# A change to a kernel

A Trainium2 kernel in raw Bass. Each change is traced through the code before it is run; then its result is given, and at the end why.

## The inputs

From the reference program:

~~~python
kernel_name = 'mk_xattn_seq_d1_seqx_r2_9019f8'
~~~

The reference program's inputs, by name, type and shape:

~~~text
x: float32 [8, 1024, 1024]
ctx_2048: float32 [8, 64, 1024]
mask_BxS2_bf1: bool [8, 64]
L0_xattn_Wq: float32 [1024, 1024]
L0_xattn_Wk: float32 [1024, 1024]
L0_xattn_Wv: float32 [1024, 1024]
L0_xattn_Wo: float32 [1024, 1024]
L0_xattn_ln_gamma: float32 [1024]
L0_xattn_ln_beta: float32 [1024]
L0_xattn_gate: float32 [1]
~~~

## The kernel

This version passes the check below.

~~~python
from contextlib import ExitStack
import concourse.bass as bass
from concourse import mybir
ALU = mybir.AluOpType
ACT = mybir.ActivationFunctionType
AX = mybir.AxisListType
F32 = mybir.dt.float32
F32R = mybir.dt.float32r
U8 = mybir.dt.uint8
P = 128
EPS = 1e-5
HEAD = 64
def xattn_kernel(nc, x, x_t, ctx_x, mask, wq_t, wk_t, wv_t, wo_t, gamma, beta, gate, out):
    rows, D = x.shape
    B, S = mask.shape
    T = rows // B
    TB = 512
    NBLK = T // TB
    NC = D // P
    UNITS = NBLK * NC
    TILES = T // P
    TPB = TB // P
    CT = B * S // P
    G = NC // 2
    GROUPS = TPB * 2
    WSLOTS = 4
    SCORES_LAG, TRANSPOSE_LAG, VALUES_LAG, STORE_LAG = 1, 2, 3, 4
    assert NBLK == 2 and NC == 8 and CT == 4 and B * S == TB
    k_scr = nc.dram_tensor("k_scratch", [P, NC, B * S], F32, kind="Internal").ap()
    vhi_scr = nc.dram_tensor("v_hi_scratch", [B * S, D], F32, kind="Internal").ap()
    vlo_scr = nc.dram_tensor("v_lo_scratch", [B * S, D], F32, kind="Internal").ap()
    ot_scr = nc.dram_tensor("o_t_scratch", [B * D, T], F32, kind="Internal").ap()
    with ExitStack() as ctx:
        def sb(name, shape, dt=F32):
            return ctx.enter_context(nc.sbuf_tensor(name, shape, dt))
        def sem(name):
            return ctx.enter_context(nc.semaphore(name))
        def sems(name, n):
            return [sem(f"{name}{i}") for i in range(n)]
        banks = ctx.enter_context(nc.psum_tensor("banks", [P, 8, 512], F32))
        w_hi = sb("w_hi", [P, NC, D], F32R)
        w_lo = sb("w_lo", [P, NC, D], F32R)
        act_in = sb("act_in", [P, NC, TB])
        act_hi = sb("act_hi", [P, 2, NC, TB], F32R)
        act_lo = sb("act_lo", [P, 2, NC, TB], F32R)
        w_stage = sb("w_stage", [P, WSLOTS, D])
        k_diag = sb("k_diag", [P, NC, P])
        v_diag_hi = sb("v_diag_hi", [P, NC, P], F32R)
        v_diag_lo = sb("v_diag_lo", [P, NC, P], F32R)
        q_t = sb("q_t", [P, 2, TB])
        probs = sb("probs", [P, 4, TB])
        p_hi = sb("p_hi", [P, 2, TB], F32R)
        p_lo = sb("p_lo", [P, 2, TB], F32R)
        o_t = sb("o_t", [P, 2, TB])
        ident = sb("ident", [P, P])
        mask_u8 = sb("mask_u8", [P, B, S], U8)
        mask_bias = sb("mask_bias", [P, B, S])
        gamma_s = sb("gamma_s", [P, NC])
        beta_s = sb("beta_s", [P, NC])
        gate_s = sb("gate_s", [P, 1])
        tanh_gate = sb("tanh_gate", [P, 1])
        neg_half = sb("neg_half", [P, 1])
        stats = sb("stats", [P, CT, 2, 6])
        mean_var = sb("mean_var", [P, CT, 2])
        var_eps = sb("var_eps", [P, CT])
        rstd = sb("rstd", [P, CT])
        neg_max = sb("neg_max", [P, 2, GROUPS])
        row_sum = sb("row_sum", [P, 2, GROUPS])
        row_rec = sb("row_rec", [P, 2, GROUPS])
        ctx_n = act_in[:].rearrange("p c t -> p (c t)").rearrange("p (i d) -> p i d", i=CT)
        a_hi, a_lo = act_hi[:, 1], act_lo[:, 1]
        ring_hi = act_hi[:, 0].rearrange("p c t -> p (c t)").rearrange("p (s d) -> p s d", s=WSLOTS)
        ring_lo = act_lo[:, 0].rearrange("p c t -> p (c t)").rearrange("p (s d) -> p s d", s=WSLOTS)
        stage_slots = w_stage[:].rearrange("p s (h t) -> p (s h) t", h=2)
        v_out_hi = [stage_slots[:, i, :] for i in range(2 * CT)]
        v_out_lo = [probs[:, i, :] for i in range(4)] + [o_t[:, i, :] for i in range(2)] + \
                   [p_hi[:, i, :].bitcast(F32) for i in range(2)]
        res = [probs[:, 0:2, :], probs[:, 2:4, :], q_t[:, :, :], o_t[:, :, :]]
        consts_in = sem("consts_in")
        ident_zero = sem("ident_zero")
        ident_made = sem("ident_made")
        diag_zeroed = sem("diag_zeroed")
        mask_step = sem("mask_step")
        gate_ready = sem("gate_ready")
        ctx_in = sems("ctx_in", CT)
        stats_made = sem("stats_made")
        mean_made = sem("mean_made")
        var_added = sem("var_added")
        rstd_made = sem("rstd_made")
        normed = sem("normed")
        a_transposed = sem("a_transposed")
        a_scaled = sem("a_scaled")
        a_hi_made = sem("a_hi_made")
        a_lo_made = sem("a_lo_made")
        w_in = sems("w_in", WSLOTS)
        w_hi_made = sem("w_hi_made")
        kv_lo_made = sem("kv_lo_made")
        qo_lo_made = sem("qo_lo_made")
        k_done = sem("k_done")
        wv_used = sem("wv_used")
        k_copied = sem("k_copied")
        k_stored = sems("k_stored", 4)
        v_hi_copied = sem("v_hi_copied")
        v_lo_copied = sem("v_lo_copied")
        v_stored = sem("v_stored")
        k_in = sems("k_in", G)
        v_in = sems("v_in", G)
        act_loaded = sems("act_loaded", NC)
        act_hi_made = sem("act_hi_made")
        act_lo_made = sem("act_lo_made")
        q_done = sem("q_done")
        q_copied = sem("q_copied")
        scores_done = sem("scores_done")
        masked = sem("masked")
        max_done = sem("max_done")
        shifted = sem("shifted")
        exp_done = sem("exp_done")
        sum_done = sem("sum_done")
        rec_done = sem("rec_done")
        probs_done = sem("probs_done")
        p_transposed = sem("p_transposed")
        p_hi_made = sem("p_hi_made")
        p_lo_made = sem("p_lo_made")
        o_done = sem("o_done")
        o_copied = sem("o_copied")
        o_stored = sems("o_stored", 2)
        res_in = sems("res_in", 4)
        out_done = sem("out_done")
        out_added = sem("out_added")
        out_stored = sems("out_stored", 4)
        def wait(eng, s, value):
            if not isinstance(value, int) or value > 0:
                eng.wait_ge(s, value)
        def steps(b, lags):
            for j in range(UNITS):
                for stage, lag in lags:
                    ju = j - lag
                    if ju >= 0:
                        stage(b, ju)
                    elif not isinstance(b, int) or b > 0:
                        stage(b - 1, ju + UNITS)
        def last_steps(lags):
            for j in range(max(lag for _, lag in lags)):
                for stage, lag in lags:
                    if j < lag:
                        stage(B - 1, j - lag + UNITS)
        def all_batches(eng, lags):
            steps(0, lags)
            with eng.Fori(1, B - 1) as b:
                steps(b, lags)
            steps(B - 1, lags)
            last_steps(lags)
        def weight_chunk(w):
            c = w % NC
            return (wk_t, wv_t, wq_t, wo_t)[w // NC][c * P:(c + 1) * P, :]
        def split_target(w):
            if NC <= w < 2 * NC:
                return ring_hi[:, w % WSLOTS, :], ring_lo[:, w % WSLOTS, :]
            return w_hi[:, w % NC, :], w_lo[:, w % NC, :]
        block = ctx.enter_context(nc.Block())
        @block.sync
        def _(sp):
            def load_weight(w):
                if w - WSLOTS >= 2 * NC:
                    sp.wait_ge(qo_lo_made, w - WSLOTS - 2 * NC + 1)
                else:
                    wait(sp, kv_lo_made, w - WSLOTS + 1)
                sp.dma_start(w_stage[:, w % WSLOTS, :], weight_chunk(w)).then_inc(w_in[w % WSLOTS], 16)
            def load_act(b, blk, c, src):
                sp.dma_start(act_in[:, c, :], src[bass.ds(b * D + c * P, P), blk * TB:(blk + 1) * TB]
                             ).then_inc(act_loaded[c], 16)
            def load_k(b, q):
                for h in range(2):
                    r = slice(h * HEAD, (h + 1) * HEAD)
                    sp.dma_start(k_diag[r, 2 * q:2 * q + 2, r],
                                 k_scr[r, 2 * q:2 * q + 2, bass.ds(b * S, S)]).then_inc(k_in[q], 16)
            def load_v(b, q):
                for h in range(2):
                    r = slice(h * HEAD, (h + 1) * HEAD)
                    for diag, scr in ((v_diag_hi, vhi_scr), (v_diag_lo, vlo_scr)):
                        src = scr[bass.ds(b * S, S), 2 * q * P:(2 * q + 2) * P].rearrange(
                            "s (g e) -> s g e", g=2)[:, :, r]
                        sp.dma_start(diag[r, 2 * q:2 * q + 2, r].bitcast(F32), src).then_inc(v_in[q], 16)
            for i in range(CT):
                sp.dma_start(ctx_n[:, i, :], ctx_x[i * P:(i + 1) * P, :]).then_inc(ctx_in[i], 16)
            sp.dma_start(gamma_s[:], gamma).then_inc(consts_in, 16)
            sp.dma_start(beta_s[:], beta).then_inc(consts_in, 16)
            sp.dma_start(gate_s[:], gate.partition_broadcast(P)).then_inc(consts_in, 16)
            sp.dma_start(mask_u8[:], mask.partition_broadcast(P)).then_inc(consts_in, 16)
            for w in range(13):
                load_weight(w)
            for p in range(NC):
                sp.wait_ge(k_copied, p + 1)
                sp.dma_start(k_scr[:, p, :], probs[:, p % 4, :]).then_inc(k_stored[p % 4], 16)
            sp.wait_ge(a_transposed, NC)
            for c in range(NC):
                load_act(0, 0, c, x_t)
            for w in range(13, 24):
                load_weight(w)
            for s in k_stored:
                sp.wait_ge(s, 32)
            sp.wait_ge(diag_zeroed, 3)
            for q in range(G):
                load_k(0, q)
            for c in range(NC):
                sp.wait_ge(act_lo_made, c + 1)
                load_act(0, 1, c, x_t)
            for i in range(2 * CT):
                sp.wait_ge(v_lo_copied, i + 1)
                r, cols = slice(i // 2 * P, (i // 2 + 1) * P), slice(i % 2 * 512, (i % 2 + 1) * 512)
                sp.dma_start(vhi_scr[r, cols], v_out_hi[i]).then_inc(v_stored, 16)
                sp.dma_start(vlo_scr[r, cols], v_out_lo[i]).then_inc(v_stored, 16)
            sp.wait_ge(v_stored, 64 * CT)
            for q in range(G):
                load_v(0, q)
            for w in range(24, 24 + WSLOTS):
                load_weight(w)
            def store_o(b, j):
                u = b * UNITS + j
                sp.wait_ge(o_copied, u + 1)
                sp.dma_start(ot_scr[bass.ds(b * D + j % NC * P, P), j // NC * TB:(j // NC + 1) * TB],
                             o_t[:, j % 2, :]).then_inc(o_stored[j % 2], 16)
            def load_next_kv(b, j):
                if j < NC or j % 2 == 0 or (isinstance(b, int) and b == B - 1):
                    return
                sp.wait_ge(o_done, b * UNITS + j + 1)
                load_k(b + 1, (j - NC) // 2)
                load_v(b + 1, (j - NC) // 2)
            def load_block_after_next(b, j):
                blk, c = j // NC, j % NC
                sp.wait_ge(act_lo_made, (b * NBLK + blk + 1) * NC + c + 1)
                if isinstance(b, int) and b == B - 1:
                    sp.wait_ge(o_stored[c % 2], 16 * ((blk * NC + c) // 2 + 1))
                    load_act(0, blk, c, ot_scr)
                else:
                    load_act(b + 1, blk, c, x_t)
            all_batches(sp, [(load_block_after_next, 0), (store_o, STORE_LAG), (load_next_kv, STORE_LAG)])
            for w in range(24 + WSLOTS, 32):
                load_weight(w)
            for s in o_stored:
                sp.wait_ge(s, 16 * B * UNITS // 2)
            def load_res(b, j):
                v = b * TILES + j
                if isinstance(b, int) and b == 0 and j < 4:
                    sp.wait_ge(p_transposed, B * UNITS)
                else:
                    sp.wait_ge(out_stored[j % 4], 16 * (b * (TILES // 4) + j // 4))
                sp.dma_start(res[j % 4], x[bass.ds(v * P, P), :].rearrange("p (a n) -> p a n", a=2)
                             ).then_inc(res_in[j % 4], 16)
            def load_out_block(b, j):
                blk = j // TPB
                if isinstance(b, int) and b == B - 1:
                    return
                for c in (2 * (j % TPB), 2 * (j % TPB) + 1):
                    sp.wait_ge(act_lo_made, ((B + b) * NBLK + blk + 1) * NC + c + 1)
                    load_act(b + 1, blk, c, ot_scr)
            def store_out(b, j):
                v = b * TILES + j
                sp.wait_ge(out_added, v + 1)
                sp.dma_start(out[bass.ds(v * P, P), :].rearrange("p (a n) -> p a n", a=2), res[j % 4]
                             ).then_inc(out_stored[j % 4], 16)
            def out_batch(b):
                last = isinstance(b, int) and b == B - 1
                for j in range(TILES):
                    if j + 2 < TILES:
                        load_res(b, j + 2)
                    elif not last:
                        load_res(b + 1, j + 2 - TILES)
                    load_out_block(b, j)
                    store_out(b, j)
            load_res(0, 0)
            load_res(0, 1)
            out_batch(0)
            with sp.Fori(1, B - 1) as b:
                out_batch(b)
            out_batch(B - 1)
            for s in out_stored:
                sp.wait_ge(s, 16 * B * TILES // 4)
        @block.gpsimd
        def _(pool):
            nc.gpsimd.memset(ident[:], 0.0).then_inc(ident_zero, 1)
            pool.wait_ge(ident_zero, 1)
            nc.gpsimd.affine_select(out=ident[:], in_=ident[:], compare_op=ALU.not_equal, fill=1.0, base=0,
                                    pattern=[[-1, P]], channel_multiplier=1).then_inc(ident_made, 1)
            nc.gpsimd.memset(neg_half[:], -0.5).then_inc(ident_zero, 1)
            pool.wait_ge(ident_zero, 2)
            for i in range(CT):
                pool.wait_ge(var_added, i + 1)
                nc.gpsimd.tensor_tensor(rstd[:, i:i + 1], var_eps[:, i:i + 1], neg_half[:], ALU.pow
                                        ).then_inc(rstd_made, 1)
            for w in range(2 * NC):
                if w == NC:
                    nc.gpsimd.memset(k_diag[:], 0.0).then_inc(diag_zeroed, 1)
                    nc.gpsimd.memset(v_diag_hi[:].bitcast(F32), 0.0).then_inc(diag_zeroed, 1)
                    nc.gpsimd.memset(v_diag_lo[:].bitcast(F32), 0.0).then_inc(diag_zeroed, 1)
                hi, lo = split_target(w)
                pool.wait_ge(w_hi_made, w + 1)
                nc.gpsimd.tensor_tensor(lo, w_stage[:, w % WSLOTS, :], hi.bitcast(F32), ALU.subtract
                                        ).then_inc(kv_lo_made, 1)
            def split_lo(n, par, c):
                pool.wait_ge(act_hi_made, n * NC + c + 1)
                nc.gpsimd.tensor_tensor(act_lo[:, par, c, :], act_in[:, c, :], act_hi[:, par, c, :].bitcast(F32),
                                        ALU.subtract).then_inc(act_lo_made, 1)
            for c in range(NC):
                split_lo(0, 0, c)
            def normalise(b, j):
                u = b * UNITS + j
                pr = probs[:, j % 4, :].rearrange("p (g s) -> p g s", s=S)
                rec = row_rec[:, j % 2, :].unsqueeze(2).to_broadcast([P, GROUPS, S])
                pool.wait_ge(rec_done, u + 1)
                nc.gpsimd.tensor_tensor(pr, pr, rec, ALU.mult).then_inc(probs_done, 1)
            def split_next(b, j):
                split_lo(b * NBLK + j // NC + 1, (j // NC + 1) % 2, j % NC)
            all_batches(pool, [(split_next, 0), (normalise, TRANSPOSE_LAG)])
            def out_batch(b):
                for j in range(TILES):
                    blk = j // TPB
                    if isinstance(b, int) and b == B - 1 and blk == 1:
                        continue
                    for c in (2 * (j % TPB), 2 * (j % TPB) + 1):
                        split_lo((B + b) * NBLK + blk + 1, (blk + 1) % 2, c)
            with pool.Fori(0, B - 1) as b:
                out_batch(b)
            out_batch(B - 1)
        @block.scalar
        def _(act):
            def split_weight_hi(w):
                act.wait_ge(w_in[w % WSLOTS], 16 * (w // WSLOTS + 1))
                if NC + WSLOTS <= w < 2 * NC:
                    act.wait_ge(wv_used, w - NC - WSLOTS + 1)
                elif w == 2 * NC:
                    act.wait_ge(k_done, 2)
                nc.scalar.copy(split_target(w)[0], w_stage[:, w % WSLOTS, :]).then_inc(w_hi_made, 1)
            def split_hi(n, par, c):
                nc.scalar.copy(act_hi[:, par, c, :], act_in[:, c, :]).then_inc(act_hi_made, 1)
            for w in range(WSLOTS):
                split_weight_hi(w)
            act.wait_ge(consts_in, 64)
            nc.scalar.activation(tanh_gate[:], gate_s[:], ACT.Tanh).then_inc(gate_ready, 1)
            for c in range(NC):
                act.wait_ge(a_scaled, c + 1)
                nc.scalar.copy(a_hi[:, c, :], q_t[:, c % 2, :]).then_inc(a_hi_made, 1)
                if c < NC - WSLOTS:
                    split_weight_hi(WSLOTS + c)
            def copy_k(half):
                act.wait_ge(k_done, half + 1)
                for p in range(4 * half, 4 * half + 4):
                    if p >= 4:
                        act.wait_ge(k_stored[p % 4], 16)
                    nc.scalar.mul(probs[:, p % 4, :], banks[:, p, :], HEAD ** -0.5).then_inc(k_copied, 1)
            copy_k(0)
            for w in range(NC, NC + WSLOTS):
                split_weight_hi(w)
            copy_k(1)
            for w in range(NC + WSLOTS, 3 * NC):
                split_weight_hi(w)
            for c in range(NC):
                act.wait_ge(act_loaded[c], 16)
                act.wait_ge(wv_used, 5 + c // 2)
                split_hi(0, 0, c)
            act.wait_ge(wv_used, NC)
            act.wait_ge(qo_lo_made, NC)
            for i in range(2 * CT):
                nc.scalar.copy(v_out_hi[i].bitcast(F32R), banks[:, i, :]).then_inc(v_hi_copied, 1)
            def copy_q(b, j):
                u = b * UNITS + j
                act.wait_ge(q_done, u + 1)
                wait(act, scores_done, u - 1)
                nc.scalar.copy(q_t[:, j % 2, :], banks[:, j % 2, :]).then_inc(q_copied, 1)
            def split_next(b, j):
                n = b * NBLK + j // NC
                act.wait_ge(act_loaded[j % NC], 16 * (n + 2))
                if j % NC == 0:
                    if isinstance(b, int) and b == 0 and j == 0:
                        act.wait_ge(wv_used, NC)
                    else:
                        act.wait_ge(q_done, n * NC)
                split_hi(n + 1, (j // NC + 1) % 2, j % NC)
            def exponential(b, j):
                u = b * UNITS + j
                act.wait_ge(shifted, u + 1)
                nc.scalar.activation(probs[:, j % 4, :], probs[:, j % 4, :], ACT.Exp).then_inc(exp_done, 1)
            def split_p_hi(b, j):
                u = b * UNITS + j
                act.wait_ge(p_transposed, u + 1)
                wait(act, o_done, u - 1)
                if isinstance(b, int) and b == 0 and j == 0:
                    act.wait_ge(v_stored, 64 * CT)
                nc.scalar.copy(p_hi[:, j % 2, :], banks[:, 4 + j % 2, :]).then_inc(p_hi_made, 1)
            def copy_o(b, j):
                u = b * UNITS + j
                act.wait_ge(o_done, u + 1)
                wait(act, o_stored[j % 2], b * (16 * UNITS // 2) + 16 * (j // 2))
                nc.scalar.copy(o_t[:, j % 2, :], banks[:, 6 + j % 2, :]).then_inc(o_copied, 1)
            all_batches(act, [(copy_q, 1), (split_p_hi, VALUES_LAG), (split_next, 0),
                              (copy_o, STORE_LAG), (exponential, SCORES_LAG)])
            act.wait_ge(q_done, B * UNITS)
            for w in range(24, 32):
                split_weight_hi(w)
            def out_batch(b):
                for j in range(TILES):
                    blk = j // TPB
                    if isinstance(b, int) and b == B - 1 and blk == 1:
                        continue
                    n = (B + b) * NBLK + blk
                    for c in (2 * (j % TPB), 2 * (j % TPB) + 1):
                        act.wait_ge(act_loaded[c], 16 * (n + 2))
                        if c == 0:
                            if isinstance(b, int) and b == 0 and j == 0:
                                act.wait_ge(q_done, B * UNITS)
                            else:
                                act.wait_ge(out_done, (b * NBLK + blk) * TPB)
                        split_hi(n + 1, (blk + 1) % 2, c)
            out_batch(0)
            with act.Fori(1, B - 1) as b:
                out_batch(b)
            out_batch(B - 1)
        @block.vector
        def _(dve):
            def normalise_context(i):
                dve.wait_ge(rstd_made, i + 1)
                nc.vector.tensor_scalar(ctx_n[:, i, :], ctx_n[:, i, :], mean_var[:, i, 0:1], rstd[:, i:i + 1],
                                        ALU.subtract, ALU.mult).then_inc(normed, 1)
            for i in range(CT):
                dve.wait_ge(ctx_in[i], 16)
                for h in range(2):
                    nc.vector.bn_stats(stats[:, i, h, :], ctx_n[:, i, h * 512:(h + 1) * 512]).then_inc(stats_made, 1)
                dve.wait_ge(stats_made, 2 * i + 2)
                nc.vector.bn_aggr(mean_var[:, i, :], stats[:, i, :, :]).then_inc(mean_made, 1)
                dve.wait_ge(mean_made, i + 1)
                nc.vector.tensor_scalar(var_eps[:, i:i + 1], mean_var[:, i, 1:2], EPS, None, ALU.add
                                        ).then_inc(var_added, 1)
                if i > 0:
                    normalise_context(i - 1)
            normalise_context(CT - 1)
            def split_weight_lo(w):
                hi, lo = split_target(w)
                dve.wait_ge(w_hi_made, w + 1)
                nc.vector.tensor_tensor(lo, w_stage[:, w % WSLOTS, :], hi.bitcast(F32), ALU.subtract
                                        ).then_inc(qo_lo_made, 1)
            dve.wait_ge(consts_in, 64)
            for c in range(NC):
                dve.wait_ge(a_transposed, c + 1)
                if c >= 2:
                    dve.wait_ge(a_lo_made, c - 1)
                nc.vector.tensor_scalar(q_t[:, c % 2, :], banks[:, 4 + c % 4, :], gamma_s[:, c:c + 1], beta_s[:, c:c + 1],
                                        ALU.mult, ALU.add).then_inc(a_scaled, 1)
                dve.wait_ge(a_hi_made, c + 1)
                nc.vector.tensor_tensor(a_lo[:, c, :], q_t[:, c % 2, :], a_hi[:, c, :].bitcast(F32), ALU.subtract
                                        ).then_inc(a_lo_made, 1)
            bias_flat, mask_flat = mask_bias[:], mask_u8[:]
            nc.vector.tensor_scalar(bias_flat, mask_flat, -1.0, 3e38, ALU.add, ALU.mult).then_inc(mask_step, 1)
            dve.wait_ge(mask_step, 1)
            nc.vector.tensor_scalar(bias_flat, bias_flat, 3e38, None, ALU.mult).then_inc(mask_step, 1)
            for w in range(2 * NC, 3 * NC):
                split_weight_lo(w)
            for s in k_stored:
                dve.wait_ge(s, 32)
            for i in range(2 * CT):
                dve.wait_ge(v_hi_copied, i + 1)
                nc.vector.tensor_tensor(v_out_lo[i].bitcast(F32R), banks[:, i, :], v_out_hi[i],
                                        ALU.subtract).then_inc(v_lo_copied, 1)
            def split_p_lo(b, j):
                u = b * UNITS + j
                dve.wait_ge(p_hi_made, u + 1)
                nc.vector.tensor_tensor(p_lo[:, j % 2, :], banks[:, 4 + j % 2, :], p_hi[:, j % 2, :].bitcast(F32),
                                        ALU.subtract).then_inc(p_lo_made, 1)
            def grouped(j):
                return probs[:, j % 4, :].rearrange("p (g s) -> p g s", s=S)
            def sum_rows(b, j):
                u = b * UNITS + j
                dve.wait_ge(exp_done, u + 1)
                nc.vector.reduce_sum(row_sum[:, j % 2, :], grouped(j), AX.X).then_inc(sum_done, 1)
            def invert_sums(b, j):
                u = b * UNITS + j
                dve.wait_ge(sum_done, u + 1)
                wait(dve, probs_done, u - 1)
                nc.vector.reciprocal(row_rec[:, j % 2, :], row_sum[:, j % 2, :]).then_inc(rec_done, 1)
            def mask_scores(b, j):
                u = b * UNITS + j
                dve.wait_ge(scores_done, u + 1)
                wait(dve, p_transposed, u - 3)
                if isinstance(b, int) and b == 0 and j == 0:
                    dve.wait_ge(v_stored, 64 * CT)
                bias = mask_bias[:, bass.ds(b, 1), :].to_broadcast([P, GROUPS, S])
                scores = banks[:, 2 + j % 2, :].rearrange("p (g s) -> p g s", s=S)
                nc.vector.tensor_tensor(grouped(j), scores, bias, ALU.add).then_inc(masked, 1)
            def row_max(b, j):
                u = b * UNITS + j
                dve.wait_ge(masked, u + 1)
                nc.vector.tensor_reduce(neg_max[:, j % 2, :], grouped(j), AX.X, ALU.max, negate=True
                                        ).then_inc(max_done, 1)
            def shift(b, j):
                u = b * UNITS + j
                dve.wait_ge(max_done, u + 1)
                top = neg_max[:, j % 2, :].unsqueeze(2).to_broadcast([P, GROUPS, S])
                nc.vector.tensor_tensor(grouped(j), grouped(j), top, ALU.add).then_inc(shifted, 1)
            all_batches(dve, [(sum_rows, TRANSPOSE_LAG), (split_p_lo, VALUES_LAG), (invert_sums, TRANSPOSE_LAG),
                              (mask_scores, SCORES_LAG), (row_max, SCORES_LAG), (shift, SCORES_LAG)])
            for w in range(24, 32):
                split_weight_lo(w)
            def out_batch(b):
                for j in range(TILES):
                    v = b * TILES + j
                    if isinstance(b, int) and b == 0 and j == 0:
                        dve.wait_ge(gate_ready, 1)
                    dve.wait_ge(out_done, v + 1)
                    dve.wait_ge(res_in[j % 4], 16 * (b * (TILES // 4) + j // 4 + 1))
                    k = 2 * (j % 4)
                    nc.vector.scalar_tensor_tensor(out=res[j % 4], in0=banks[:, k:k + 2, :], scalar=tanh_gate[:, 0:1],
                                                   in1=res[j % 4], op0=ALU.mult, op1=ALU.add).then_inc(out_added, 1)
            out_batch(0)
            with dve.Fori(1, B - 1) as b:
                out_batch(b)
            out_batch(B - 1)
        @block.tensor
        def _(pe):
            def product(to, w_parts, m_parts, first, last):
                (wh, wl), (mh, ml) = w_parts, m_parts
                pe.matmul(to, wl, mh, start=first, stop=False)
                pe.matmul(to, wh, ml, start=False, stop=False)
                return pe.matmul(to, wh, mh, start=False, stop=last)
            pe.wait_ge(ident_made, 1)
            def transpose_context(c):
                if c >= 4:
                    pe.wait_ge(a_scaled, c - 3)
                for i in range(CT):
                    if c == 0:
                        pe.wait_ge(normed, i + 1)
                    t = pe.transpose(banks[:, 4 + c % 4, i * P:(i + 1) * P], ctx_n[:, i, c * P:(c + 1) * P], ident[:])
                t.then_inc(a_transposed, 1)
            def k_chunk(half, c):
                if half == 0:
                    pe.wait_ge(kv_lo_made, c + 1)
                    pe.wait_ge(a_lo_made, c + 1)
                for p in range(4 * half, 4 * half + 4):
                    cols = slice(p * P, (p + 1) * P)
                    m = product(banks[:, p, :], (w_hi[:, c, cols], w_lo[:, c, cols]),
                                (a_hi[:, c, :], a_lo[:, c, :]), c == 0, c == NC - 1)
                if c == NC - 1:
                    m.then_inc(k_done, 1)
            for c in range(4):
                transpose_context(c)
            for c in range(NC):
                k_chunk(0, c)
                if c < 4:
                    transpose_context(4 + c)
            for c in range(NC):
                k_chunk(1, c)
            for c in range(NC):
                w = NC + c
                pe.wait_ge(kv_lo_made, w + 1)
                for i in range(2 * CT):
                    if c == 0:
                        pe.wait_ge(k_copied, i + 1)
                    rows_, cols = slice(i // 2 * P, (i // 2 + 1) * P), slice(i % 2 * 512, (i % 2 + 1) * 512)
                    m = product(banks[:, i, :], (a_hi[:, c, rows_], a_lo[:, c, rows_]),
                                (ring_hi[:, w % WSLOTS, cols], ring_lo[:, w % WSLOTS, cols]), c == 0, c == NC - 1)
                m.then_inc(wv_used, 1)
            def q_part(b, j, chunks):
                u, blk, p = b * UNITS + j, j // NC, j % NC
                n = b * NBLK + blk
                if 0 in chunks:
                    wait(pe, q_copied, u - 1)
                    if isinstance(b, int) and b == 0 and j < 2:
                        pe.wait_ge(v_lo_copied, j + 1)
                    if isinstance(b, int) and b == 0 and j == 0:
                        pe.wait_ge(qo_lo_made, NC)
                for c in chunks:
                    if p == 0:
                        pe.wait_ge(act_lo_made, n * NC + c + 1)
                    cols = slice(p * P, (p + 1) * P)
                    m = product(banks[:, j % 2, :], (w_hi[:, c, cols], w_lo[:, c, cols]),
                                (act_hi[:, blk, c, :], act_lo[:, blk, c, :]), c == 0, c == NC - 1)
                if NC - 1 in chunks:
                    m.then_inc(q_done, 1)
            def q_first(b, j):
                q_part(b, j, range(0, NC // 2))
            def q_second(b, j):
                q_part(b, j, range(NC // 2, NC))
            def scores(b, j):
                u, p = b * UNITS + j, j % NC
                pe.wait_ge(q_copied, u + 1)
                wait(pe, masked, u - 1)
                if isinstance(b, int) and b == 0 and j < 2:
                    pe.wait_ge(v_lo_copied, 3 + j)
                if j < NC and p % 2 == 0:
                    pe.wait_ge(k_in[p // 2], 32 * b + 32)
                for t in range(TPB):
                    cols = slice(t * P, (t + 1) * P)
                    m = pe.matmul(banks[:, 2 + j % 2, cols], q_t[:, j % 2, cols], k_diag[:, p, :],
                                  start=True, stop=True)
                m.then_inc(scores_done, 1)
            def transpose_p(b, j):
                u = b * UNITS + j
                pe.wait_ge(probs_done, u + 1)
                wait(pe, p_lo_made, u - 1)
                if isinstance(b, int) and b == 0 and j < 2:
                    pe.wait_ge(v_lo_copied, 5 + j)
                for t in range(TPB):
                    cols = slice(t * P, (t + 1) * P)
                    m = pe.transpose(banks[:, 4 + j % 2, cols], probs[:, j % 4, cols], ident[:])
                m.then_inc(p_transposed, 1)
            def values(b, j):
                u, p = b * UNITS + j, j % NC
                pe.wait_ge(p_lo_made, u + 1)
                wait(pe, o_copied, u - 1)
                if isinstance(b, int) and b == 0 and j < 2:
                    pe.wait_ge(v_lo_copied, 7 + j)
                if j < NC and p % 2 == 0:
                    pe.wait_ge(v_in[p // 2], 64 * b + 64)
                product(banks[:, 6 + j % 2, :], (v_diag_hi[:, p, :], v_diag_lo[:, p, :]),
                        (p_hi[:, j % 2, :], p_lo[:, j % 2, :]), True, True).then_inc(o_done, 1)
            all_batches(pe, [(q_first, 0), (scores, SCORES_LAG), (values, VALUES_LAG), (q_second, 0),
                             (transpose_p, TRANSPOSE_LAG)])
            def out_batch(b):
                for j in range(TILES):
                    v, blk, t = b * TILES + j, j // TPB, j % TPB
                    n = (B + b) * NBLK + blk
                    first = isinstance(b, int) and b == 0 and j == 0
                    wait(pe, out_added, v - 3)
                    if first:
                        pe.wait_ge(o_copied, B * UNITS)
                    for c in range(NC):
                        if t == 0:
                            pe.wait_ge(act_lo_made, n * NC + c + 1)
                        if first:
                            pe.wait_ge(qo_lo_made, NC + c + 1)
                        rows_ = slice(t * P, (t + 1) * P)
                        for h in range(2):
                            cols = slice(h * 512, (h + 1) * 512)
                            m = product(banks[:, 2 * (j % 4) + h, :],
                                        (act_hi[:, blk, c, rows_], act_lo[:, blk, c, rows_]),
                                        (w_hi[:, c, cols], w_lo[:, c, cols]), c == 0, c == NC - 1)
                    m.then_inc(out_done, 1)
            out_batch(0)
            with pe.Fori(1, B - 1) as b:
                out_batch(b)
            out_batch(B - 1)
def kernel(x, ctx_2048, mask_BxS2_bf1, L0_xattn_Wq, L0_xattn_Wk, L0_xattn_Wv, L0_xattn_Wo,
           L0_xattn_ln_gamma, L0_xattn_ln_beta, L0_xattn_gate):
    import numpy as np
    import concourse.bacc as bacc
    from concourse.bass_utils import run_bass_kernel_spmd
    x = np.asarray(x)
    b, t, d = x.shape
    def laid(a):
        return np.ascontiguousarray(a)
    arrays = {
        "x": laid(x.reshape(b * t, d)),
        "x_t": laid(x.transpose(0, 2, 1).reshape(b * d, t)),
        "ctx_x": laid(np.asarray(ctx_2048).reshape(-1, d)),
        "mask": laid(np.asarray(mask_BxS2_bf1)),
        "wq_t": laid(np.asarray(L0_xattn_Wq).T),
        "wk_t": laid(np.asarray(L0_xattn_Wk).T),
        "wv_t": laid(np.asarray(L0_xattn_Wv).T),
        "wo_t": laid(np.asarray(L0_xattn_Wo).T),
        "gamma": laid(np.asarray(L0_xattn_ln_gamma).reshape(-1, P).T),
        "beta": laid(np.asarray(L0_xattn_ln_beta).reshape(-1, P).T),
        "gate": laid(np.asarray(L0_xattn_gate)),
    }
    nc = bacc.Bacc("TRN2", target_bir_lowering=False, num_devices=1)
    args = [nc.dram_tensor(name, a.shape, mybir.dt.from_np(a.dtype), kind="ExternalInput").ap()
            for name, a in arrays.items()]
    out = nc.dram_tensor("out", (b * t, d), F32, kind="ExternalOutput").ap()
    xattn_kernel(nc, *args, out)
    r = run_bass_kernel_spmd(nc, [arrays], core_ids=[0])
    return r.results[0]["out"].reshape(b, t, d)
~~~

## The check

Each version is built for the chip and then run in the instruction-level simulator with its race detector on. The run must end, and the outputs must be finite and agree with the reference within bounds. A version can fail by a data race, a semaphore race, a deadlock, NaN or inf, wrong values, a read of memory that it has not written, or a refusal by the build. The simulator fills memory that was never written with NaN and refuses most reads of bytes that still belong to an earlier tile.

## Change 1, to the kernel above

~~~diff
--- before.py
+++ after.py
@@ -102,7 +102,7 @@
         k_stored = sems("k_stored", 4)
         v_hi_copied = sem("v_hi_copied")
         v_lo_copied = sem("v_lo_copied")
-        v_stored = sem("v_stored")
+        v_stored = sems("v_stored", 8)
         k_in = sems("k_in", G)
         v_in = sems("v_in", G)
         act_loaded = sems("act_loaded", NC)
@@ -139,17 +139,17 @@
                         stage(b, ju)
                     elif not isinstance(b, int) or b > 0:
                         stage(b - 1, ju + UNITS)
-        def last_steps(lags):
+        def all_batches(eng, lags, between=lambda j: None):
+            steps(0, lags)
+            with eng.Fori(1, B - 1) as b:
+                steps(b, lags)
+            steps(B - 1, lags)
             for j in range(max(lag for _, lag in lags)):
                 for stage, lag in lags:
                     if j < lag:
                         stage(B - 1, j - lag + UNITS)
-        def all_batches(eng, lags):
-            steps(0, lags)
-            with eng.Fori(1, B - 1) as b:
-                steps(b, lags)
-            steps(B - 1, lags)
-            last_steps(lags)
+                between(j)
+        WO_CHUNKS = {0: range(0, 3), 1: range(3, 6), 2: range(6, NC)}
         def weight_chunk(w):
             c = w % NC
             return (wk_t, wv_t, wq_t, wo_t)[w // NC][c * P:(c + 1) * P, :]
@@ -202,15 +202,19 @@
             sp.wait_ge(diag_zeroed, 3)
             for q in range(G):
                 load_k(0, q)
-            for c in range(NC):
-                sp.wait_ge(act_lo_made, c + 1)
-                load_act(0, 1, c, x_t)
+            def load_second_block(chunks):
+                for c in chunks:
+                    sp.wait_ge(act_lo_made, c + 1)
+                    load_act(0, 1, c, x_t)
+            load_second_block(range(0, NC // 2))
             for i in range(2 * CT):
                 sp.wait_ge(v_lo_copied, i + 1)
                 r, cols = slice(i // 2 * P, (i // 2 + 1) * P), slice(i % 2 * 512, (i % 2 + 1) * 512)
-                sp.dma_start(vhi_scr[r, cols], v_out_hi[i]).then_inc(v_stored, 16)
-                sp.dma_start(vlo_scr[r, cols], v_out_lo[i]).then_inc(v_stored, 16)
-            sp.wait_ge(v_stored, 64 * CT)
+                sp.dma_start(vhi_scr[r, cols], v_out_hi[i]).then_inc(v_stored[i], 16)
+                sp.dma_start(vlo_scr[r, cols], v_out_lo[i]).then_inc(v_stored[i], 16)
+            load_second_block(range(NC // 2, NC))
+            for s in v_stored:
+                sp.wait_ge(s, 32)
             for q in range(G):
                 load_v(0, q)
             for w in range(24, 24 + WSLOTS):
@@ -234,9 +238,8 @@
                     load_act(0, blk, c, ot_scr)
                 else:
                     load_act(b + 1, blk, c, x_t)
-            all_batches(sp, [(load_block_after_next, 0), (store_o, STORE_LAG), (load_next_kv, STORE_LAG)])
-            for w in range(24 + WSLOTS, 32):
-                load_weight(w)
+            all_batches(sp, [(load_block_after_next, 0), (store_o, STORE_LAG), (load_next_kv, STORE_LAG)],
+                        lambda j: load_weight(24 + WSLOTS + j))
             for s in o_stored:
                 sp.wait_ge(s, 16 * B * UNITS // 2)
             def load_res(b, j):
@@ -354,14 +357,20 @@
             copy_k(1)
             for w in range(NC + WSLOTS, 3 * NC):
                 split_weight_hi(w)
-            for c in range(NC):
-                act.wait_ge(act_loaded[c], 16)
-                act.wait_ge(wv_used, 5 + c // 2)
-                split_hi(0, 0, c)
+            def split_first_block(chunks):
+                for c in chunks:
+                    act.wait_ge(act_loaded[c], 16)
+                    act.wait_ge(wv_used, 5 + c // 2)
+                    split_hi(0, 0, c)
+            def copy_v_hi(banks_):
+                for i in banks_:
+                    nc.scalar.copy(v_out_hi[i].bitcast(F32R), banks[:, i, :]).then_inc(v_hi_copied, 1)
+            split_first_block(range(0, NC - 2))
             act.wait_ge(wv_used, NC)
             act.wait_ge(qo_lo_made, NC)
-            for i in range(2 * CT):
-                nc.scalar.copy(v_out_hi[i].bitcast(F32R), banks[:, i, :]).then_inc(v_hi_copied, 1)
+            copy_v_hi(range(0, 1))
+            split_first_block(range(NC - 2, NC))
+            copy_v_hi(range(1, 2 * CT))
             def copy_q(b, j):
                 u = b * UNITS + j
                 act.wait_ge(q_done, u + 1)
@@ -384,19 +393,22 @@
                 u = b * UNITS + j
                 act.wait_ge(p_transposed, u + 1)
                 wait(act, o_done, u - 1)
-                if isinstance(b, int) and b == 0 and j == 0:
-                    act.wait_ge(v_stored, 64 * CT)
+                if isinstance(b, int) and b == 0 and j < 2:
+                    act.wait_ge(v_stored[6 + j], 32)
                 nc.scalar.copy(p_hi[:, j % 2, :], banks[:, 4 + j % 2, :]).then_inc(p_hi_made, 1)
             def copy_o(b, j):
                 u = b * UNITS + j
                 act.wait_ge(o_done, u + 1)
                 wait(act, o_stored[j % 2], b * (16 * UNITS // 2) + 16 * (j // 2))
+                if isinstance(b, int) and b == 0 and j < 2:
+                    act.wait_ge(v_stored[4 + j], 32)
                 nc.scalar.copy(o_t[:, j % 2, :], banks[:, 6 + j % 2, :]).then_inc(o_copied, 1)
+            def split_wo_hi(j):
+                act.wait_ge(q_done, B * UNITS)
+                for c in WO_CHUNKS.get(j, ()):
+                    split_weight_hi(3 * NC + c)
             all_batches(act, [(copy_q, 1), (split_p_hi, VALUES_LAG), (split_next, 0),
-                              (copy_o, STORE_LAG), (exponential, SCORES_LAG)])
-            act.wait_ge(q_done, B * UNITS)
-            for w in range(24, 32):
-                split_weight_hi(w)
+                              (copy_o, STORE_LAG), (exponential, SCORES_LAG)], split_wo_hi)
             def out_batch(b):
                 for j in range(TILES):
                     blk = j // TPB
@@ -480,8 +492,8 @@
                 u = b * UNITS + j
                 dve.wait_ge(scores_done, u + 1)
                 wait(dve, p_transposed, u - 3)
-                if isinstance(b, int) and b == 0 and j == 0:
-                    dve.wait_ge(v_stored, 64 * CT)
+                if isinstance(b, int) and b == 0 and j < 4:
+                    dve.wait_ge(v_stored[j], 32)
                 bias = mask_bias[:, bass.ds(b, 1), :].to_broadcast([P, GROUPS, S])
                 scores = banks[:, 2 + j % 2, :].rearrange("p (g s) -> p g s", s=S)
                 nc.vector.tensor_tensor(grouped(j), scores, bias, ALU.add).then_inc(masked, 1)
@@ -496,9 +508,8 @@
                 top = neg_max[:, j % 2, :].unsqueeze(2).to_broadcast([P, GROUPS, S])
                 nc.vector.tensor_tensor(grouped(j), grouped(j), top, ALU.add).then_inc(shifted, 1)
             all_batches(dve, [(sum_rows, TRANSPOSE_LAG), (split_p_lo, VALUES_LAG), (invert_sums, TRANSPOSE_LAG),
-                              (mask_scores, SCORES_LAG), (row_max, SCORES_LAG), (shift, SCORES_LAG)])
-            for w in range(24, 32):
-                split_weight_lo(w)
+                              (mask_scores, SCORES_LAG), (row_max, SCORES_LAG), (shift, SCORES_LAG)],
+                        lambda j: [split_weight_lo(3 * NC + c) for c in WO_CHUNKS[j]])
             def out_batch(b):
                 for j in range(TILES):
                     v = b * TILES + j
@@ -611,28 +622,33 @@
                     pe.wait_ge(v_in[p // 2], 64 * b + 64)
                 product(banks[:, 6 + j % 2, :], (v_diag_hi[:, p, :], v_diag_lo[:, p, :]),
                         (p_hi[:, j % 2, :], p_lo[:, j % 2, :]), True, True).then_inc(o_done, 1)
+            def out_tile(b, j, chunks):
+                v, blk, t = b * TILES + j, j // TPB, j % TPB
+                n = (B + b) * NBLK + blk
+                if 0 in chunks:
+                    if isinstance(b, int) and b == 0 and j < 4:
+                        pe.wait_ge((q_copied, masked, p_lo_made, o_copied)[j], B * UNITS)
+                    else:
+                        pe.wait_ge(out_added, v - 3)
+                for c in chunks:
+                    if t == 0:
+                        pe.wait_ge(act_lo_made, n * NC + c + 1)
+                    if isinstance(b, int) and b == 0 and j == 0:
+                        pe.wait_ge(qo_lo_made, NC + c + 1)
+                    rows_ = slice(t * P, (t + 1) * P)
+                    for h in range(2):
+                        cols = slice(h * 512, (h + 1) * 512)
+                        m = product(banks[:, 2 * (j % 4) + h, :],
+                                    (act_hi[:, blk, c, rows_], act_lo[:, blk, c, rows_]),
+                                    (w_hi[:, c, cols], w_lo[:, c, cols]), c == 0, c == NC - 1)
+                if NC - 1 in chunks:
+                    m.then_inc(out_done, 1)
             all_batches(pe, [(q_first, 0), (scores, SCORES_LAG), (values, VALUES_LAG), (q_second, 0),
-                             (transpose_p, TRANSPOSE_LAG)])
+                             (transpose_p, TRANSPOSE_LAG)], lambda j: out_tile(0, 0, WO_CHUNKS[j]))
             def out_batch(b):
                 for j in range(TILES):
-                    v, blk, t = b * TILES + j, j // TPB, j % TPB
-                    n = (B + b) * NBLK + blk
-                    first = isinstance(b, int) and b == 0 and j == 0
-                    wait(pe, out_added, v - 3)
-                    if first:
-                        pe.wait_ge(o_copied, B * UNITS)
-                    for c in range(NC):
-                        if t == 0:
-                            pe.wait_ge(act_lo_made, n * NC + c + 1)
-                        if first:
-                            pe.wait_ge(qo_lo_made, NC + c + 1)
-                        rows_ = slice(t * P, (t + 1) * P)
-                        for h in range(2):
-                            cols = slice(h * 512, (h + 1) * 512)
-                            m = product(banks[:, 2 * (j % 4) + h, :],
-                                        (act_hi[:, blk, c, rows_], act_lo[:, blk, c, rows_]),
-                                        (w_hi[:, c, cols], w_lo[:, c, cols]), c == 0, c == NC - 1)
-                    m.then_inc(out_done, 1)
+                    if not (isinstance(b, int) and b == 0 and j == 0):
+                        out_tile(b, j, range(NC))
             out_batch(0)
             with pe.Fori(1, B - 1) as b:
                 out_batch(b)
~~~

### Trace

1. The hunks in order.
   - `v_stored` becomes eight semaphores.
   - `all_batches` absorbs `last_steps` and calls `between(j)` after each trailing step. `WO_CHUNKS` deals out chunks 0-2, 3-5 and 6-7.
   - SP: the second-block loads of `act_in` are split around the v stores. Each v store pair counts on `v_stored[i]`, and all eight are awaited at 32. Weight loads 28..31 move into `between`.
   - ACT: the first-block split is interleaved with the copies of banks 0..7. `split_p_hi` and `copy_o` wait on single `v_stored` entries. The Wo hi splits move into `between`.
   - DVE: `mask_scores` waits on `v_stored[j]`, and the Wo lo splits move into `between`.
   - PE: output tile 0 (banks 0 and 1) moves into `between`, with new first waits for tiles 0..3.

2. Do the single `v_stored` waits cover each reused buffer? `v_out_lo` is probs 0..3 at i=0..3, o_t 0..1 at i=4,5 and p_hi 0..1 at i=6,7. `mask_scores` waits `v_stored[j]` for j<4 before writing `grouped(j)`. `copy_o` waits `v_stored[4 + j]` before o_t, and `split_p_hi` waits `v_stored[6 + j]` before p_hi. Each entry gets 16 from the hi store and 16 from the lo store, so 32 means both have landed. The Trainium skill's DMA page states that only the full increment means the data has landed, and 32 is the total of the pair. The hi halves sit in `w_stage`; SP awaits all eight entries before `load_weight(24)`. Covered.

3. Does splitting the first block lose a wait? Chunks 0..5 wait `wv_used` up to 7, and 6 and 7 wait for 8. `act_hi[:, 0, c]` overlays ring slot c//2, last read at `wv_used` 5 + c//2, which is exactly the wait. Bank 0 is copied after `wv_used` 8 and `qo_lo_made` 8, so the PE product is complete and `w_stage` is free. Banks 1..7 come later on the same queue. No access is left uncovered.

4. Can SP's new order stall? `load_second_block(range(0, 4))` needs `act_lo_made` 4, fed by ACT chunks 0..3. The v stores need `v_lo_copied` 1..8, fed by ACT copies and DVE, neither of which needs second-block data. Chunks 4..7 then need `act_lo_made` 8, fed by ACT chunks 6 and 7, issued after bank 0's copy. ACT's `split_next` for j=4 needs the second load of chunk 4, issued after the v stores, which finish without it. This ends cleanly.

5. Trailing steps, PE side. PE's longest lag is 3, so j=0..2, matching the three `WO_CHUNKS` keys. At j=0: scores(15), values(13), transpose(14), then `out_tile(0, 0, 0..2)`, which waits `q_copied` at 16B. ACT's `copy_q(15)` runs in its own j=0, so bank 0 and bank 1 have been drained. The first half `act_hi[:, 0]` holds block 2B, made by `split_next` at b=B-1, j=8..15, and each chunk waits `act_lo_made`. Overwriting `w_hi` is held back by ACT's `act.wait_ge(q_done, B * UNITS)`. The moved tile reads ordered data.

6. Replaced first waits for tiles 1..3: `masked`, `p_lo_made` and `o_copied` at 16B cover the last readers of banks 2-3, 4-5 and 6-7. For bank pair 4-5, ACT's p_hi read precedes p_lo through `p_hi_made`. Tile 4 onward uses `out_added` at v-3. These hold.

7. Do the Wo loads keep up with ACT? SP's longest lag is 4, so j=0..3, and `lambda j: load_weight(24 + WSLOTS + j)` loads 28, 29, 30 and 31 at j=0, 1, 2 and 3, each after that step's stages. ACT's longest lag is also 4, with Wo chunks w=24..26 at j=0, 27..29 at j=1, and 30, 31 at j=2.

8. j=0. ACT: `copy_q(15)`, `split_p_hi(13)`, `copy_o(12)`, `exponential(15)`, then w=24..26, loaded before the batches. SP: `store_o(12)` is released by `copy_o(12)`; `load_weight(28)` waits `qo_lo_made` 9, given by DVE's lo of 24 in its own j=0. DVE's shift(15) precedes its Wo work, so `exponential(15)` is released. Progress.

9. j=1. ACT: `split_p_hi(14)`, `copy_o(13)`, then 27, 28, 29. SP's j=1 stage `store_o(13)` is released by `copy_o(13)`; load 29 waits `qo_lo_made` 10, from lo of 25. Both arrive. Progress.

10. j=2. ACT: `split_p_hi(15)`, `copy_o(14)`, then `split_weight_hi(30)` and `split_weight_hi(31)`. Load 30 comes from SP's j=2, after `store_o(14)`, so 30 proceeds. For 31 ACT waits `w_in[3]` at 16 * (31 // 4 + 1) = 128. Slot 3 is filled by w=3, 7, ..., 31, eight loads, so 128 requires load 31 itself.

11. Who issues load 31? SP at j=3, after its stage `store_o(B-1, 15)`, which executes `sp.wait_ge(o_copied, u + 1)` with u+1 = 16B. The sixteenth copy of the last batch is ACT's `copy_o` at j=3 (3 - 4 + 16 = 15), behind the blocked `split_weight_hi(31)` on the same in-order ACT stream. Count check: `copy_o` has given 16B - 1 at that point (units through 14). Nothing else increments `o_copied`, and no other code loads w=31.

12. Does any other path release it? PE's `values(15)` completes at its j=2, so `o_done` reaches 16B, but only ACT turns that into `o_copied`. In the earlier version SP loaded 28..31 after its trailing stages, and ACT took all Wo chunks after `copy_o(15)`, so no loop existed. Here ACT waits for load 31, SP waits for copy 15, and copy 15 is behind ACT's wait.

13. Weighing: the buffer reuse and bank waits hold. The cycle between `w_in[3]` at 128 and `o_copied` at 16B depends on no timing and is met on every schedule, after the batch loops. DVE's lo of 31 and PE's chunk 7 stall with it. The forecast is a deadlock.

Verdict before the run: it deadlocks (chance of passing: 2 in 100).

### Result

The version deadlocked.

~~~text
DeadlockException: Deadlock detected!
simulate(): machine quiescent with 43 timeline(s) still parked — deadlock:
  core 0 I-1577: parked on SemWait { wait: SyncWait { sync_type: semaphore, id: 159, ant_name: Some("act_hi_made"), wait_mode: sem_ge_reg, wait_value: None, wait_reg: Some("Pool_tmp_1574") }, receive_overhead_ns: 35 }
  core 0 I-2513: parked on SemWait { wait: SyncWait { sync_type: semaphore, id: 122, ant_name: Some("w_in3"), wait_mode: sem_ge_imm, wait_value: Some(128), wait_reg: None }, receive_overhead_ns: 8 }
  core 0 I-3502: parked on SemWait { wait: SyncWait { sync_type: semaphore, id: 123, ant_name: Some("w_hi_made"), wait_mode: sem_ge_imm, wait_value: Some(32), wait_reg: None }, receive_overhead_ns: 7 }
  core 0 I-6321: parked on SemWait { wait: SyncWait { sync_type: semaphore, id: 125, ant_name: Some("qo_lo_made"), wait_mode: sem_ge_imm, wait_value: Some(16), wait_reg: None }, receive_overhead_ns: 29 }
[cut]
~~~

## Trying a fix

Steps 10 and 11 found this: the `w_in3` wait at 128 is ACT's wait for load 31, the `w_hi_made` wait at 32 is DVE's lo of 31, and `qo_lo_made` at 16 is PE's chunk 7. The Pool line, `act_hi_made`, is likely downstream.

~~~diff
--- before.py
+++ after.py
@@ -240,5 +240,5 @@
                     load_act(b + 1, blk, c, x_t)
             all_batches(sp, [(load_block_after_next, 0), (store_o, STORE_LAG), (load_next_kv, STORE_LAG)],
-                        lambda j: load_weight(24 + WSLOTS + j))
+                        lambda j: [load_weight(w) for w in ((28,), (29,), (30, 31), ())[j]])
             for s in o_stored:
                 sp.wait_ge(s, 16 * B * UNITS // 2)
~~~

Load 31 now follows `store_o` of unit 14 and needs `qo_lo_made` 12, from the lo of 27 in step 1. Neither depends on the last `copy_o`, so ACT can finish its Wo splits and release `store_o` of unit 15. Slot counts stay at eight loads and 128. The main risk is a race in the early output tile, hidden by the deadlock; a recount of its waits found none. Chance of passing: 91 in 100.

The patched version passed the check.

The pass confirms that the cycle is gone and that no second fault in the simulator lay behind it; the patched version was not run on a chip. The patch cures the fault and keeps all parts of the change. It swaps one order: `store_o` of unit 15 now stands behind load 31 and its wait for `qo_lo_made` 12. ACT's split of 31 could instead move to j=3, behind the last `copy_o`. The other hunks were not tested alone.

## Why change 1 failed

An engine's wait is met only if nothing ahead of the awaited work in its own stream needs work queued behind that wait. This comes from the code's in-order streams. Before the change, ACT took the Wo chunks only after its last `copy_o`, so SP could store unit 15 and load afterwards. The Trainium skill's hang page names unsatisfiable semaphore waits as a cause of hangs, so a chip would hang too (not run).

The trace in hindsight. Steps 10 and 11 decided it, and they hold on a recount: slot 3 takes eight loads, ACT's j=2 holds chunks 30 and 31, and `o_copied` has reached 16B - 1 when ACT stops. The message confirms step 13's claim that DVE's lo of 31 and PE's chunk 7 stall too. The patched version leaves the split `v_stored`, the reordered second-block loads and the moved output tile in place, which agrees with steps 2 to 6 in the simulator only. No deciding step rested on left-out lines: the message is cut and its printed lines show no wait on `o_copied`, so SP's half of the cycle comes from the code, and the passing patch, which moves only loads on SP, bears it out.

To carry over. When work and the waits for it are moved within several engines' streams, write out per engine which step issues each piece of work and which step first waits for it, then check that no wait ahead of the awaited work needs, directly or through other engines, work queued after the consumer's wait.
